# A change to a kernel

A Trainium2 kernel in raw Bass. Each change is traced through the code before it is run; then its result is given, and at the end why.

## The inputs

From the reference program:

~~~python
kernel_name = 'mk_hybrid_d2_jaxref_r8_10b596'
~~~

The reference program's inputs, by name, type and shape:

~~~text
L0_attn_a_x: float32 [1, 2048, 128]
L0_attn_a_W_in: float32 [3072, 128]
L0_attn_a_b_in: float32 [3072]
L0_attn_a_W_out: float32 [128, 1024]
L0_attn_a_b_out: float32 [128]
L0_attn_b_qkv_w: float32 [384, 128]
L0_attn_b_qkv_b: float32 [384]
L0_attn_b_kn_g: float32 [8]
L0_attn_b_kn_b: float32 [8]
L0_attn_b_vn_g: float32 [8]
L0_attn_b_vn_b: float32 [8]
L0_attn_b_temperature: float32 [16, 1, 1]
L0_attn_b_attn_bias: float32 [16, 8, 8]
L0_attn_b_p1_w: float32 [128, 128]
L0_attn_b_p1_b: float32 [128]
L0_attn_b_p2_w: float32 [128, 128]
L0_attn_b_p2_b: float32 [128]
L0_ffn_gate_w1: float32 [128, 128]
L0_ffn_gate_b1: float32 [128]
L0_ffn_gate_w2: float32 [8, 128]
L0_ffn_gate_b2: float32 [8]
L0_ffn_W1: float32 [512, 128]
L0_ffn_b1: float32 [512]
L0_ffn_W2: float32 [128, 512]
L0_ffn_b2: float32 [128]
L0_ffn_TW1: float32 [8, 512, 128]
L0_ffn_Tb1: float32 [8, 512]
L0_ffn_TW2: float32 [8, 128, 512]
L0_ffn_Tb2: float32 [8, 128]
L1_attn_a_Wq: float32 [128, 128]
L1_attn_a_bq: float32 [128]
L1_attn_a_Wk: float32 [128, 128]
L1_attn_a_bk: float32 [128]
L1_attn_a_Wv: float32 [128, 128]
L1_attn_a_bv: float32 [128]
L1_attn_a_Wo: float32 [128, 128]
L1_attn_a_bo: float32 [128]
L1_attn_b_ln_g: float32 [128]
L1_attn_b_ln_b: float32 [128]
L1_attn_b_qkv_w: float32 [384, 128]
L1_attn_b_qkv_b: float32 [384]
L1_attn_b_gate_w: float32 [128, 128]
L1_attn_b_gate_b: float32 [128]
L1_attn_b_proj_w: float32 [128, 128]
L1_attn_b_proj_b: float32 [128]
L1_ffn_W_r: float32 [128, 128]
L1_ffn_W_k: float32 [128, 128]
L1_ffn_W_v: float32 [128, 128]
L1_ffn_mu_r: float32 [128]
L1_ffn_mu_k: float32 [128]
~~~

## The kernel

This version passes the check below. Parts that the changes do not touch are left out, as marked.

~~~python
from contextlib import ExitStack
import numpy as np
import concourse.bass as bass
from concourse import mybir
ALU = mybir.AluOpType
ACT = mybir.ActivationFunctionType
AX_X = mybir.AxisListType.X
F32 = mybir.dt.float32
F32R = mybir.dt.float32r
BF16 = mybir.dt.bfloat16
P = 128
T = 2048
CW = 512
NC = T // CW
NT = T // P
EPS = 1e-5
HEADS = 16
class Scope:
    def __init__(self, nc, stack, prefix):
        self.nc, self.stack, self.prefix = nc, stack, prefix
    def sb(self, name, shape, dt=F32):
        return self.stack.enter_context(self.nc.sbuf_tensor(f"{self.prefix}_{name}", shape, dt))
    def ps(self, name, shape, dt=F32):
        return self.stack.enter_context(self.nc.psum_tensor(f"{self.prefix}_{name}", shape, dt))
    def sem(self, name):
        return self.stack.enter_context(self.nc.semaphore(f"{self.prefix}_{name}"))
def chunk(c):
    return slice(c * CW, (c + 1) * CW)
def tile(t):
    return slice(t * P, (t + 1) * P)
class Norm:
    def __init__(self, scope):
        self.mean, self.centred, self.squared, self.var, self.std, self.diag, self.spread, self.out, self.recip = (
            scope.sem(n) for n in ("mean", "centred", "squared", "var", "std", "diag", "spread", "out", "recip"))
        self.runs = 0
def layernorm(nc, norm, const, x, out):
    b = NC * norm.runs
    norm.runs += 1
    with ExitStack() as stack:
# ... lines 40 to 47 left out
        with nc.Block(no_gpsimd_drain=True) as block:
            @block.tensor
            def _(pe):
                def variances(c):
                    pe.wait_ge(norm.squared, b + c + 1)
                    for j in range(4):
                        last = nc.tensor.matmul(var[:, c, j:j + 1], sq[:, tile(4 * c + j)], const["mean"][:, 0:1],
# ... lines 55 to 58 left out
                    nc.tensor.matmul(spread[:, c], const["ones"][:], diag[:, c].rearrange("p j q -> p (j q)"),
                                     start=True, stop=True).then_inc(norm.spread, 1)
                for c in range(NC):
                    nc.tensor.matmul(spread[:, c], const["mean"][:], x[:, chunk(c)],
                                     start=True, stop=True).then_inc(norm.mean, 1)
# ... lines 64 to 69 left out
            def _(act):
# ... lines 71 to 73 left out
                def root(c):
                    act.wait_ge(norm.var, b + c + 1)
                    nc.scalar.activation(std[:, c], var[:, c, 0:4], ACT.Sqrt, bias=const["eps"][:]).then_inc(norm.std, 1)
# ... lines 77 to 82 left out
            def _(dve):
                def diagonal(c):
# ... lines 85 to 87 left out
                    nc.vector.tensor_tensor(diag[:, c], const["ident"][:, None, :].broadcast_to([P, 4, P]),
                                            rstd[:, c, :, None].broadcast_to([P, 4, P]),
                                            ALU.mult).then_inc(norm.diag, 1)
                def scale(c):
                    dve.wait_ge(norm.spread, b + c + 1)
                    dve.wait_ge(norm.centred, b + c + 1)
                    nc.vector.tensor_tensor(out[:, chunk(c)], spread[:, c], cen[:, chunk(c)],
                                            ALU.mult).then_inc(norm.out, 1)
                for c in range(NC):
                    dve.wait_ge(norm.mean, b + c + 1)
                    nc.vector.tensor_tensor(cen[:, chunk(c)], x[:, chunk(c)], spread[:, c],
                                            ALU.subtract).then_inc(norm.centred, 1)
                diagonal(0)
                for c in range(1, NC):
                    diagonal(c)
                    scale(c - 1)
                scale(NC - 1)
KD = 64
PAIRS = HEADS * KD // P
SLOTS = 3
PROBS = 7
# ... lines 109 to 118 stand in the diff
    return ("turn", "act", p, c)
def last_maximum(p, c):
    return maxima(p, c)[-1]
def attention_schedule():
    ahead = {}
# ... lines 124 to 146 stand in the diff
            plan.append(("score", "act") + steps[i])
        if LAG <= i < len(steps) + LAG:
            plan.append(("value", None) + steps[i - LAG])
        if chunk_end(i - DEN_LAG):
            plan.append(("den", "act") + steps[i - DEN_LAG][:2])
        if chunk_end(i - OUT_LAG):
            plan.append(("out", "dve") + steps[i - OUT_LAG][:2])
        if i < len(steps):
            plan += ahead.get(steps[i], [])
    return plan
def added_with(step):
    p, c, kt = step
    return (p, c, 1) if c and kt == 0 else step
INCREMENTS = {
# ... lines 161 to 169 stand in the diff
    "added": lambda s: 1 if s[0] == "value" and added_with(s[2:]) == s[2:] else 0,
    "y_done": lambda s: 1 if s[0] == "den" else 0,
}
class Counts:
    def __init__(self, plan):
        self.at = {step: i for i, step in enumerate(plan)}
        self.sums = {}
        for sem, inc in INCREMENTS.items():
            total = 0
            self.sums[sem] = []
            for step in plan:
                total += inc(step)
                self.sums[sem].append(total)
    def after(self, sem, step):
        return self.sums[sem][self.at[step]]
def attention_a(nc, const, x, n, w_pairs, bias_pairs, value_bias, out_bias, trig):
    plan = attention_schedule()
    fills = [s for s in plan if s[1]]
    fill_no = {s: i for i, s in enumerate(fills)}
    scores = [s for s in plan if s[0] == "score"]
    score_no = {s[2:]: i for i, s in enumerate(scores)}
    after = Counts(plan).after
    def first(c, kt):
        return max(0, kt - 4 * c) * P
    def chunk_before(p, c, back):
        i = NC * p + c - back
# ... lines 196 to 214 stand in the diff
        rows = s.sb("max_rows", [8, 2, P], F32R)
        probs = s.sb("probs", [P, PROBS, 2, CW])
        den = s.sb("den", [P, 2, 2, CW])
        zero = s.sb("zero", [P, 2])
        log_den = s.sb("log_den", [P, CW])
        rden = s.sb("rden", [P, CW])
        yv = s.sb("attended", [P, 2, CW])
        slot = s.ps("slot", [P, SLOTS, 2, CW])
        acc_y = s.ps("acc_y", [P, 2, CW])
        loaded = s.sem("weights_loaded")
        out_loaded = s.sem("out_weights_and_bias_loaded")
# ... lines 226 to 232 stand in the diff
        max_done = s.sem("max_done")
        row_loaded = s.sem("max_rows_loaded")
        value_done = s.sem("value_products")
        added = s.sem("den_added")
        rden_done = s.sem("rden_done")
# ... lines 238 to 244 stand in the diff
            return probs[:, score_no[step] % PROBS]
        with nc.Block(no_gpsimd_drain=True) as block:
# ... lines 247 to 269 stand in the diff
                        sp.wait_ge(dve_read, after("dve_read", step))
                        sp.wait_ge(loaded, 48 * (p + 1))
                        load(p + 1)
                    elif kind == "out" and step[3] == NC - 1 and p + 1 < PAIRS:
                        sp.wait_ge(filled, after("filled", step))
# ... lines 275 to 281 stand in the diff
                        no = fill_no[step]
                        if no >= SLOTS:
                            old = fills[no - SLOTS]
                            if old[1] == "dve":
                                pe.wait_ge(dve_read, after("dve_read", old))
                            else:
# ... lines 288 to 318 stand in the diff
                        last = nc.tensor.transpose(sl[0:8, 0, 0:P], mx[:, c].rearrange("p h j -> p (h j)"),
                                                   const["ident"][:])
                    elif kind == "score":
# ... lines 322 to 340 stand in the diff
                        if kt == 0 and chunk_before(p, c, 2):
                            pe.wait_ge(y_done, after("y_done", ("den", "act") + chunk_before(p, c, 2)))
                        if kt == 4 * c:
                            pe.wait_ge(dve_read, after("dve_read", ("v", "dve", p, c)))
                        a = first(c, kt)
                        for h in range(2):
                            last = nc.tensor.matmul(acc_y[KD * h:KD * h + KD, c % 2, a:],
                                                    v[:, kt, KD * h:KD * h + KD], probs_of(step[2:])[:, h, a:],
                                                    start=(kt == 0), stop=(kt == 4 * c + 3))
                        last.then_inc(value_done, 1)
                    elif kind == "den":
                        c = step[3]
                        pe.wait_ge(added, after("added", ("value", None, p, c, 4 * c + 3)))
                        for h in range(2):
                            last = nc.tensor.matmul(sl[KD * h:KD * h + KD, 0], const["ones"][:, 0:KD], den[:, c % 2, h],
                                                    start=True, stop=True)
                    elif kind == "out":
                        c = step[3]
                        if c == 0:
                            pe.wait_ge(out_loaded, 16 + 16 * (p + 1))
                        pe.wait_ge(y_done, after("y_done", ("den", "act", p, c)))
                        last = nc.tensor.matmul(sl[:, 0], wo[:], yv[:, c % 2], start=True, stop=True)
                    if step[1]:
                        last.then_inc(filled, 1)
            @block.scalar
            def _(act):
                nc.scalar.preload_act_table_set("natural_log_exp_and_others")
# ... lines 368 to 383 stand in the diff
                    if kind == "turn":
                        c = step[3]
                        act.wait_ge(filled, after("filled", step))
                        if chunk_before(p, c, 2):
                            act.wait_ge(row_loaded, after("row_loaded", turn(*chunk_before(p, c, 2))))
                        nc.scalar.activation(rows[:, c % 2], sl[0:8, 0, 0:P], ACT.Copy,
                                             scale=-1.0).then_inc(act_read, 1)
                    elif kind == "den":
                        c = step[3]
                        act.wait_ge(filled, after("filled", step))
                        nc.scalar.activation(log_den[:], sl[:, 0], ACT.Ln).then_inc(act_read, 1)
                        act.wait_ge(act_read, after("act_read", step))
                        if chunk_before(p, c, 1):
                            act.wait_ge(y_done, after("y_done", ("den", "act") + chunk_before(p, c, 1)))
                        nc.scalar.activation(rden[:], log_den[:], ACT.Exp, scale=-1.0).then_inc(rden_done, 1)
                    else:
                        c, kt = step[3:]
                        act.wait_ge(filled, after("filled", step))
                        no = score_no[step[2:]]
                        if no >= PROBS:
                            old = scores[no - PROBS][2:]
                            act.wait_ge(value_done, after("value_done", ("value", None) + old))
                            act.wait_ge(added, after("added", ("value", None) + added_with(old)))
                        a = first(c, kt)
                        nc.scalar.activation(probs_of(step[2:])[:, :, a:], sl[:, :, a:], ACT.Exp,
                                             scale=1.0 / 8.0).then_inc(act_read, 1)
# ... lines 410 to 416 stand in the diff
                    if INCREMENTS["added"](step):
                        c, kt = step[3:]
                        pool.wait_ge(lo_done, subtractions)
                        if adds:
                            pool.wait_ge(added, adds)
                        adds += 1
                        pool.wait_ge(act_read, after("act_read", ("score", "act", p, c, kt)))
                        a = first(c, kt)
                        src = probs_of(step[2:])[:, :, a:]
                        dst = den[:, c % 2, :, a:]
                        if kt <= 1 and chunk_before(p, c, 2):
                            pool.wait_ge(filled, after("filled", ("den", "act") + chunk_before(p, c, 2)))
                        if kt == 0:
                            nc.gpsimd.tensor_tensor(dst, src, zero[:, :, None].broadcast_to([P, 2, CW]),
                                                    ALU.add).then_inc(added, 1)
                        elif c and kt == 1:
                            nc.gpsimd.tensor_tensor(dst, probs_of((p, c, 0)), src, ALU.add).then_inc(added, 1)
# ... lines 434 to 458 stand in the diff
                    if kind == "den":
                        c = step[3]
# ... lines 461 to 485 stand in the diff
                        nc.vector.tensor_tensor(v[:, 4 * c:4 * c + 4], sl[:, 0].rearrange("p (t e) -> p t e", e=P),
                                                vbias[:, None, :].broadcast_to([P, 4, P]), ALU.add).then_inc(dve_read, 1)
                    elif kind == "max":
                        qt, g = step[3:]
                        c, j = qt // 4, qt % 4
                        keys = min(CW, (qt + 1) * P - g * CW)
                        dve.wait_ge(filled, after("filled", step))
                        o = part[:, c, :, j, g:g + 1] if c else mx[:, c, :, j:j + 1]
                        nc.vector.tensor_reduce(o, sl[:, :, 0:keys], AX_X, ALU.max).then_inc(dve_read, 1)
                        if step == last_maximum(p, c):
                            dve.wait_ge(dve_read, after("dve_read", step))
# ... lines 497 to 501 left out
                    elif kind == "out":
                        c = step[3]
                        dve.wait_ge(filled, after("filled", step))
                        nc.vector.tensor_tensor(x[:, chunk(c)], sl[:, 0], x[:, chunk(c)], ALU.add).then_inc(dve_read, 1)
                dve.wait_ge(dve_read, after("dve_read", fills[-1]))
                nc.vector.tensor_scalar(x[:], x[:], obias[:, 0:1], None, ALU.add).then_inc(x_biased, 1)
HD = P // HEADS
# ... lines 509 to 516 left out
def project_narrow(nc, n, wq, wk, wv, bq, bk, bv, q_stack, q_cleared, scratch, k_scratch, v_scratch):
    with ExitStack() as stack:
        s = Scope(nc, stack, "ph")
        full = s.sb("full", [P, 2, T])
# ... lines 521 to 528 left out
        hi_done = s.sem("hi_done")
        rest_done = s.sem("rest_done")
        mid_done = s.sem("mid_done")
        lo_done = s.sem("lo_done")
# ... lines 533 to 535 left out
        items = [(w, c) for c in range(NC) for w in range(2)]
        def stack_rows(eng, w, j):
            eng.wait_ge(stored[j], 32)
            src = scratch[w, j].rearrange("(pair par d) x -> par d pair x", par=2, d=HD)
            for t, term in enumerate(TERMS):
                if term[w] == j:
                    for par in range(2):
                        r = slice(64 * par + HD * t, 64 * par + HD * t + HD)
                        dst = q_stack[r] if w == 0 else k_scratch[par][HD * t:HD * t + HD]
                        eng.dma_start(dst, src[par]).then_inc(stacked[w], 16)
        with nc.Block(no_gpsimd_drain=True) as block:
            @block.tensor
            def _(pe):
# ... lines 549 to 551 left out
                for g in range(4):
                    pe.wait_ge(full_done, g + 1)
                    for j in range(4):
                        last = nc.tensor.matmul(acc[:, g, tile(j)], n[:, tile(4 * g + j)], wv, start=True, stop=True)
                    last.then_inc(projected, 1)
            @block.vector
            def _(dve):
# ... lines 559 to 573 left out
                for g in range(4):
                    dve.wait_ge(projected, 8 + g + 1)
                    for r in range(QUADS):
                        src = acc[:, g].rearrange("p (t j r d) -> p t j r d", t=4, j=4, r=4)[:, :, :, r]
# ... lines 578 to 606 left out
def softmax_over_heads(nc, const, x, att, q_stack, k_scratch, v_scratch, w_out, b_out):
# ... lines 608 to 610 left out
    SLOTS = 3
    K_BUFS = 3
# ... lines 613 to 629 left out
        mx = s.sb("maxima", [P, 2, CW], BF16)
# ... lines 631 to 703 left out
                            last = nc.tensor.matmul(sl[:, e], const["neg_ident_bf"][:], mx[:, g % 2],
                                                    start=maxima_first, stop=not maxima_first)
# ... lines 706 to 744 left out
                        nc.tensor.matmul(total[:], const["ident"][:], part[:, i], start=(i == 3), stop=False)
# ... lines 746 to 748 left out
                        last = nc.tensor.matmul(total[:], const["ident"][:], part[:, i], start=False, stop=(i == 2))
# ... lines 750 to 825 left out
                def maxima(g):
                    dve.wait_ge(read, number["R", g, SL - 1] + 1)
                    if g >= 2:
                        dve.wait_ge(filled, number["E", g - 2, SL - 1] + 1)
                    r = rounded[:, g % 2]
                    for k, m in enumerate((8, 4, 2, 1)):
                        if k:
                            dve.wait_ge(tree, 4 * g + k)
                        o = r[:, 0:m] if m > 1 else mx[:, g % 2:g % 2 + 1]
                        nc.vector.tensor_tensor(o, r[:, 0:m], r[:, m:2 * m], ALU.max).then_inc(tree, 1)
# ... lines 836 to 946 left out
                nc.vector.tensor_scalar(spread[:], const["ones"][:], rmean[:, 1:2], None, ALU.mult).then_inc(averaged, 1)
# ... lines 948 to 980 left out
        old = s.sb("before", [P, 2, T])
# ... lines 982 to 1033 left out
GH = HEADS
# ... lines 1035 to 1041 left out
        mean = s.sb("mean", [P, NT, 2, GH])
# ... lines 1043 to 1054 left out
        step = s.sem("norm_steps")
# ... lines 1056 to 1192 left out
        items = [(m, c) for c in range(NC) for m in range(2)]
# ... lines 1194 to 1200 left out
                    nc.tensor.matmul(ps[:, c], const["mean"][:], gate[:, chunk(c)], start=True, stop=True).then_inc(mean_ps, 1)
# ... lines 1202 to 1252 left out
def linear_attention(nc, const, x, q, k, v_ext, w, vec):
    with ExitStack() as stack:
# ... lines 1255 to 1264 left out
        qk = s.ps("qk", [P, 4, CW])
# ... lines 1266 to 1272 left out
        turned = s.sem("k_turned")
        tok_in = s.sem("k_tok_in")
        masked = s.sem("masked")
# ... lines 1276 to 1294 left out
        with nc.Block(no_gpsimd_drain=True) as block:
            @block.gpsimd
            def _(pool):
                nc.gpsimd.memset(v_pad[:], 0.0).then_inc(cleared, 1)
                pool.wait_ge(cleared, 1)
                def emit(step, base):
# ... lines 1301 to 1308 left out
                    for r in range(4):
                        src = v_ext[:, bass.ts(t, 1), 0:P].rearrange("p o (j r d) -> p (o j) r d", j=4, r=4)[:, :, r]
# ... lines 1311 to 1313 left out
            def _(pe):
                pe.wait_ge(cleared, 1)
                def emit(step, base):
                    if has(step, base, 1):
# ... lines 1318 to 1323 left out
                        for g in range(4):
                            last = nc.tensor.matmul(qk[:, g], k_tile[:, b], q_spread[:, b, 4 * g:4 * g + 4]
                                                    .rearrange("p h q -> p (h q)"), start=True, stop=True)
                        last.then_inc(qk_ps, 1)
                        nc.tensor.transpose(kt_ps[:, 0:P], k_tile[:, b], const["ident"][:]).then_inc(turned, 1)
                    if has(step, base, 0):
# ... lines 1330 to 1337 left out
                        for m in range(2):
                            for pos in range(HEADS):
# ... lines 1340 to 1342 left out
                                last = nc.tensor.matmul(nd_ps[32 * j:32 * j + 32, b, tile(m)], lhs, prod[:, b, h],
# ... lines 1344 to 1355 left out
            def _(act):
                def emit(step, base):
                    if has(step, base, 0):
# ... lines 1359 to 1361 left out
                        nc.scalar.activation(nd[:, 1, bass.ts(t, P)], nd_ps[:, b, tile(1)], ACT.Identity,
                                             bias=const["eps"][:]).then_inc(nd_out, 1)
# ... lines 1364 to 1371 left out
            def _(dve):
                nc.vector.memset(state[:, 0], 0.0).then_inc(st_out, 1)
                def spread_q(t, b):
                    if not (isinstance(t, int) and t < 2):
                        dve.wait_ge(qk_ps, t - 1)
                    nc.vector.tensor_tensor(q_spread[:, b], q[:, bass.ts(t, P)][:, None, :].broadcast_to([P, HEADS, P]),
                                            w["head_cols"][:, :, None].broadcast_to([P, HEADS, P]),
                                            ALU.mult).then_inc(spread, 1)
                spread_q(0, 0)
                def emit(step, base):
                    if has(step, base, 2):
                        spread_q(base + step + 2, step % 2)
                    if has(step, base, 1):
# ... lines 1385 to 1388 left out
                        nc.vector.tensor_tensor(prod[:, b], qk[:].rearrange("p g (h q) -> p (g h) q", h=4),
                                                const["causal"][:, None, :].broadcast_to([P, HEADS, P]),
                                                ALU.mult).then_inc(masked, 1)
                    if has(step, base, 0) and has(step, base, 1):
                        t, b = base + step, step % 2
                        dve.wait_ge(st_done, t + 1)
                        nc.vector.tensor_tensor(state[:, 1 - b], st_ps[:, 0:2 * P], w["head_mask2"],
                                                ALU.mult).then_inc(st_out, 1)
                loop(dve, emit)
                for c in range(NC):
# ... lines 1399 to 1401 left out
                    nc.vector.tensor_tensor(att[:, chunk(c)], nd[:, 0, chunk(c)], rden[:, chunk(c)],
                                            ALU.mult).then_inc(scaled, 1)
# ... lines 1404 to 1407 left out
class Loads:
    def __init__(self, nc, scope, dram, names, label):
        self.nc, self.dram, self.names = nc, dram, names
        self.sem = scope.sem(f"{label}_loaded")
        self.tiles = {k: scope.sb(f"w_{k}", list(dram[k].shape), dram[k].dtype) for k in names}
    def start(self):
        with self.nc.Block(no_gpsimd_drain=True) as block:
            @block.sync
            def _(sp):
                for k in self.names:
                    sp.dma_start(self.tiles[k][:], self.dram[k]).then_inc(self.sem, 16)
    def finish(self):
        with self.nc.Block(no_gpsimd_drain=True) as block:
            @block.sync
# ... lines 1422 to 1428 stand in the diff
    v_scratch = nc.dram_tensor("v_scratch", (P, NT, HEADS * 32), F32, kind="Internal").ap()
    with ExitStack() as stack:
        s = Scope(nc, stack, "net")
        x = s.sb("x", [P, T])
        n_pad = s.sb("normed", [P, T + 1])
        n = n_pad[:, 1:T + 1]
# ... lines 1435 to 1441 left out
        with nc.Block(no_gpsimd_drain=True) as block:
            @block.sync
            def _(sp):
                sp.dma_start(x[:], dram["x"]).then_inc(x_loaded, 16)
                sp.wait_ge(x_loaded, 16)
# ... lines 1447 to 1453 left out
        with ExitStack() as inner:
            trig = Loads(nc, Scope(nc, inner, "trig"), dram, ("trig",), "trig")
# ... lines 1456 to 1460 left out
        with ExitStack() as inner:
            weights = Loads(nc, Scope(nc, inner, "l0"), dram,
# ... lines 1463 to 1480 left out
        with ExitStack() as inner:
            si = Scope(nc, inner, "l1a")
            weights = Loads(nc, si, dram, ("hs_w", "hs_vec", "hs_v_b"), "l1a")
# ... lines 1484 to 1492 left out
            hw, hv = w["hs_w"], w["hs_vec"]
# ... lines 1494 to 1496 left out
        with ExitStack() as inner:
            si = Scope(nc, inner, "l1b")
            weights = Loads(nc, si, dram, ("mix_w", "mix_mu", "la_w", "la_vec", "la_v_b", "la_mask", "la_head_cols",
# ... lines 1500 to 1524 left out
        with nc.Block(no_gpsimd_drain=True) as block:
            @block.sync
            def _(sp):
                sp.dma_start(out, x[:]).then_inc(stored, 16)
                sp.wait_ge(stored, 16)
def shape_constants():
    f, b = np.float32, mybir.dt.np(BF16)
    masked = -1e30
    heads = np.kron(np.eye(HEADS), np.ones((HD, HD))).astype(f)
# ... lines 1534 to 1539 stand in the diff
    sin, cos = np.sin(angle).astype(f).T, np.cos(angle).astype(f).T
# ... lines 1541 to 1550 stand in the diff
def lay_out(a):
    d = shape_constants()
    heads = d.pop("heads")
    rows = lambda r: np.broadcast_to(r, (P,) + r.shape)
    cols = lambda *v: np.stack(v, 1)
    weights = lambda *w: np.concatenate([m.T for m in w], 1)
# ... lines 1557 to 1567 stand in the diff
    d["aa_bias"] = cols(*biases)
    d["aa_value_bias"] = rows(b[2 * hw:])
    d["aa_out_bias"] = a["L0_attn_a_b_out"][:, None]
    f = {k[len("L0_ffn_"):]: v for k, v in a.items() if k.startswith("L0_ffn_")}
    down = lambda m: m.T.reshape(FT, P, P).transpose(1, 0, 2).reshape(P, FF)
    d["ff_gate1"], d["ff_gate2"], d["ff_gate_b2"] = f["gate_w1"].T, f["gate_w2"].T, rows(f["gate_b2"])
    d["ff_vec"] = cols(f["gate_b1"], *f["b1"].reshape(FT, P), f["b2"])
    d["ff_tb"] = np.concatenate([f["Tb1"].T.reshape(FT, P, EXPERTS), f["Tb2"].T[None]], 0).transpose(1, 0, 2)
    d["ff_w1"], d["ff_w2"] = f["W1"].T, down(f["W2"])
    d["ff_tw1"] = f["TW1"].transpose(2, 0, 1).reshape(P, EXPERTS * FF)
# ... lines 1578 to 1582 left out
    bias = np.zeros((P, P), c["attn_bias"].dtype)
# ... lines 1584 to 1598 left out
def kernel(**inputs):
# ... lines 1600 to 1603 left out
    dram = {k: nc.dram_tensor(f"in_{k}", v.shape, mybir.dt.from_np(v.dtype), kind="ExternalInput").ap()
# ... lines 1605 to 1609 left out
~~~

## The check

Each version is built for the chip and then run in the instruction-level simulator with its race detector on. The run must end, and the outputs must be finite and agree with the reference within bounds. A version can fail by a data race, a semaphore race, a deadlock, NaN or inf, wrong values, a read of memory that it has not written, or a refusal by the build. The simulator fills memory that was never written with NaN and refuses most reads of bytes that still belong to an earlier tile.

## Change 1, to the kernel above

~~~diff
--- before.py
+++ after.py
@@ -109,10 +109,10 @@
 LAG = 2
 DEN_LAG = LAG + 2
 OUT_LAG = LAG + 4
-PAIR_COLS = 6 * P
-def prepare(p, c):
-    return [("rope", "dve", p, 1, c), ("rope", "dve", p, 0, c), ("v", "dve", p, c), ("hi", None, p, 1, c),
-            ("hi", None, p, 0, c), ("lo", None, p, 1, c), ("lo", None, p, 0, c)]
+PAIR_COLS = 4 * P
+def prepare(p, c, at=(0, 0, 0, 0, 0)):
+    return list(zip(at, [("rope", "dve", p, c), ("v", "dve", p, c), ("turned", None, p, c), ("hi", None, p, c),
+                         ("lo", None, p, c)]))
 def maxima(p, c):
     return [("max", "dve", p, qt, g) for qt in range(4 * c, 4 * c + 4) for g in range(c + 1)]
 def turn(p, c):
@@ -124,23 +124,26 @@
     def place(p, c, kts, items):
         for k, item in enumerate(items):
             ahead.setdefault((p, c, kts[k * len(kts) // len(items)]), []).append(item)
+    def place_each(p, c, items):
+        for kt, item in items:
+            place(p, c, [kt], [item])
     for p in range(PAIRS):
-        place(p, 0, range(0, 4), prepare(p, 2))
         if p:
             place(p, 0, [1], [turn(p, 1)])
-        place(p, 1, range(0, 5), maxima(p, 2))
-        place(p, 1, range(4, 8), prepare(p, 3))
-        place(p, 1, [6], [turn(p, 2)])
+        place_each(p, 0, prepare(p, 2, (0, 1, 2, 3, 3)))
+        place(p, 1, [5], [turn(p, 2)])
+        place(p, 1, range(0, 4), maxima(p, 2))
+        place_each(p, 1, prepare(p, 3, (3, 4, 5, 6, 6)))
+        place(p, 2, [9], [turn(p, 3)])
         place(p, 2, range(0, 8), maxima(p, 3))
-        place(p, 2, [10], [turn(p, 3)])
         if p + 1 < PAIRS:
-            place(p, 3, range(4, 8), prepare(p + 1, 0))
-            place(p, 3, range(8, 10), maxima(p + 1, 0))
-            place(p, 3, range(9, 11), prepare(p + 1, 1))
+            place_each(p, 3, prepare(p + 1, 0, (4, 5, 6, 7, 7)))
+            place_each(p, 3, prepare(p + 1, 1, (8, 9, 10, 11, 11)))
             place(p, 3, [11], [turn(p + 1, 0)])
+            place(p, 3, range(9, 11), maxima(p + 1, 0))
             place(p, 3, range(12, 16), maxima(p + 1, 1))
     steps = [(p, c, kt) for p in range(PAIRS) for c in range(NC) for kt in range(4 * c + 4)]
-    plan = prepare(0, 0) + prepare(0, 1) + maxima(0, 0) + [turn(0, 0)] + maxima(0, 1) + [turn(0, 1)]
+    plan = [item for c in range(2) for _, item in prepare(0, c)] + maxima(0, 0) + [turn(0, 0)] + maxima(0, 1) + [turn(0, 1)]
     chunk_end = lambda i: i >= 0 and i < len(steps) and steps[i][2] == 4 * steps[i][1] + 3
     for i in range(len(steps) + OUT_LAG):
         if i < len(steps):
@@ -161,9 +164,11 @@
     "filled": lambda s: 1 if s[1] else 0,
     "dve_read": lambda s: 1 if s[1] == "dve" else 0,
     "act_read": lambda s: 1 if s[1] == "act" else 0,
-    "rotated": lambda s: 1 if s[0] == "rope" else 0,
-    "hi_done": lambda s: 4 if s[0] == "hi" else 0,
-    "lo_done": lambda s: 2 if s[0] == "lo" else 0,
+    "parted": lambda s: 3 if s[0] == "rope" else 0,
+    "swapped": lambda s: 64 if s[0] == "rope" else 0,
+    "rotated": lambda s: 1 if s[0] == "turned" else 0,
+    "hi_done": lambda s: 1 if s[0] == "hi" else 0,
+    "lo_done": lambda s: 1 if s[0] == "lo" else 0,
     "max_done": lambda s: 1 if s[0] == "max" and s == last_maximum(s[2], s[3] // 4) else 0,
     "row_loaded": lambda s: 32 if s[0] == "turn" else 0,
     "value_done": lambda s: 1 if s[0] == "value" else 0,
@@ -196,19 +201,20 @@
         return (i // NC, i % NC) if i >= 0 else None
     with ExitStack() as stack:
         s = Scope(nc, stack, "aa")
-        w = s.sb("weights", [P, 5 * P])
+        w = s.sb("weights", [P, 3 * P])
         wo = s.sb("out_weights", [P, P])
-        bias = s.sb("bias", [P, 4])
+        bias = s.sb("bias", [P, 2])
         vbias = s.sb("value_bias", [P, P])
         cos, sin = trig[:, 0], trig[:, 1]
         obias = s.sb("out_bias", [P, 1])
-        t1 = s.sb("turned", [P, 2, CW])
-        t2 = s.sb("straight", [P, 2, CW])
+        straight = s.sb("straight", [P, 2, CW])
+        across = s.sb("across", [P, 2, CW])
+        swap = s.sb("across_swapped", [P, 2, CW])
         y = s.sb("rotated", [P, 2, CW])
-        q_hi = [s.sb(f"q_hi{h}", [P, T], F32R) for h in range(2)]
-        q_lo = [s.sb(f"q_lo{h}", [KD + 1, T], F32R) for h in range(2)]
-        k_st = [s.sb(f"k_stack{h}", [P, T], F32R) for h in range(2)]
-        k_one = [s.sb(f"k_one{h}", [KD + 1, T], F32R) for h in range(2)]
+        hi = s.sb("hi", [P, 2, T], F32R)
+        lo = s.sb("lo", [P, 2, T], F32R)
+        less = s.sb("less_max", [P, T], F32R)
+        one_row = s.sb("one_row", [P, P], F32R)
         v = s.sb("values", [P, NT, P])
         part = s.sb("part_max", [P, NC, 2, 4, NC])
         mx = s.sb("maxima", [P, NC, 2, 4])
@@ -226,7 +232,8 @@
         filled = s.sem("slots_filled")
         dve_read = s.sem("slots_read_dve")
         act_read = s.sem("slots_read_act")
-        turned = s.sem("rope_turned")
+        parted = s.sem("rope_products")
+        swapped = s.sem("rope_swapped")
         rotated = s.sem("rope_rotated")
         hi_done = s.sem("hi_written")
         lo_done = s.sem("lo_written")
@@ -238,7 +245,7 @@
         y_done = s.sem("attended_done")
         prepared = s.sem("ones_and_zeros_prepared")
         x_biased = s.sem("x_biased")
-        hi_rows = {0: slice(0, KD), 1: slice(KD, P)}
+        rows_of = (slice(0, KD), slice(KD, P))
         def slot_of(step):
             return slot[:, fill_no[step] % SLOTS]
         def probs_of(step):
@@ -247,23 +254,32 @@
             @block.sync
             def _(sp):
                 def load(p):
-                    sp.dma_start(w[:], w_pairs[:, PAIR_COLS * p:PAIR_COLS * p + 5 * P]).then_inc(loaded, 16)
-                    sp.dma_start(bias[:], bias_pairs[:, 4 * p:4 * p + 4]).then_inc(loaded, 16)
+                    sp.dma_start(w[:], w_pairs[:, PAIR_COLS * p:PAIR_COLS * p + 3 * P]).then_inc(loaded, 16)
+                    sp.dma_start(bias[:], bias_pairs[:, 2 * p:2 * p + 2]).then_inc(loaded, 16)
                     sp.dma_start(vbias[:], value_bias[:, tile(p)]).then_inc(loaded, 16)
                 def load_out(p):
-                    sp.dma_start(wo[:], w_pairs[:, PAIR_COLS * p + 5 * P:PAIR_COLS * (p + 1)]).then_inc(out_loaded, 16)
+                    sp.dma_start(wo[:], w_pairs[:, PAIR_COLS * p + 3 * P:PAIR_COLS * (p + 1)]).then_inc(out_loaded, 16)
                 load(0)
                 sp.dma_start(obias[:], out_bias).then_inc(out_loaded, 16)
                 load_out(0)
+                sp.wait_ge(prepared, 4)
                 for step in plan:
                     kind, p = step[0], step[2]
-                    if kind == "turn":
+                    if kind == "rope":
+                        c = step[3]
+                        sp.wait_ge(parted, after("parted", step) - 1)
+                        if chunk_before(p, c, 1):
+                            sp.wait_ge(rotated, after("rotated", ("turned", None) + chunk_before(p, c, 1)))
+                        for block in range(4):
+                            to, of = 32 * block, 32 * (block ^ 1)
+                            sp.dma_start(swap[to:to + 32], across[of:of + 32]).then_inc(swapped, 16)
+                    elif kind == "turn":
                         c = step[3]
                         sp.wait_ge(act_read, after("act_read", step))
                         if chunk_before(p, c, 1):
                             sp.wait_ge(row_loaded, after("row_loaded", step) - 32)
                         for h in range(2):
-                            dst = q_lo[h][KD:KD + 1, chunk(c)].rearrange("o (j q) -> o j q", j=4)
+                            dst = less[KD * h:KD * h + 1, chunk(c)].rearrange("o (j q) -> o j q", j=4)
                             sp.dma_start(dst.bitcast(F32), rows[4 * h:4 * h + 4, c % 2, :].bitcast(F32))\
                                 .then_inc(row_loaded, 16)
                     elif kind == "v" and step[3] == NC - 1 and p + 1 < PAIRS:
@@ -275,7 +291,14 @@
                         load_out(p + 1)
             @block.tensor
             def _(pe):
-                pe.wait_ge(prepared, 3)
+                pe.wait_ge(prepared, 6)
+                def add_mask(o, mask):
+                    for half in range(2):
+                        for h in range(2):
+                            r = rows_of[h]
+                            last = nc.tensor.matmul(o[:, h], const["ident_halves"][r, half], mask[r, half],
+                                                    start=False, stop=(half == 1))
+                    return last
                 for step in plan:
                     kind, p = step[0], step[2]
                     if step[1]:
@@ -288,31 +311,29 @@
                                 pe.wait_ge(act_read, after("act_read", old))
                         sl = slot_of(step)
                     if kind == "rope":
-                        which, c = step[3:]
-                        if c == 0 and which == 1:
+                        c = step[3]
+                        if c == 0:
                             pe.wait_ge(loaded, 48 * (p + 1))
-                        for b in range(2):
-                            last = nc.tensor.matmul(sl[:, b], w[:, tile(2 * which + b)], n[:, chunk(c)],
-                                                    start=True, stop=True)
+                        for which in range(2):
+                            last = nc.tensor.matmul(sl[:, which], w[:, tile(which)], n[:, chunk(c)], start=True, stop=True)
                     elif kind == "v":
                         c = step[3]
                         for j in range(4):
                             last = nc.tensor.matmul(sl[:, 0, tile(j)], n[:, tile(4 * c + j)],
-                                                    w[:, tile(4)], start=True, stop=True)
+                                                    w[:, tile(2)], start=True, stop=True)
                     elif kind == "max":
                         qt, g = step[3:]
                         if step == maxima(p, qt // 4)[0]:
-                            pe.wait_ge(hi_done, after("hi_done", ("hi", None, p, 0, qt // 4)))
+                            pe.wait_ge(hi_done, after("hi_done", ("hi", None, p, qt // 4)))
                         k0 = g * CW
                         m = min(CW, (qt + 1) * P - k0)
                         diagonal = k0 + m == (qt + 1) * P
                         for h in range(2):
-                            last = nc.tensor.matmul(sl[:, h, 0:m], q_hi[h][hi_rows[h], tile(qt)],
-                                                    k_st[h][hi_rows[h], k0:k0 + m], start=True, stop=not diagonal)
+                            r = rows_of[h]
+                            last = nc.tensor.matmul(sl[:, h, 0:m], hi[r, 0, tile(qt)], hi[r, 1, k0:k0 + m],
+                                                    start=True, stop=not diagonal)
                         if diagonal:
-                            for h in range(2):
-                                last = nc.tensor.matmul(sl[:, h, m - P:m], const["ident_bf"][:],
-                                                        const["mask_q"][:], start=False, stop=True)
+                            last = add_mask(sl[:, :, m - P:m], const["mask_q"])
                     elif kind == "turn":
                         c = step[3]
                         pe.wait_ge(max_done, after("max_done", last_maximum(p, c)))
@@ -322,19 +343,20 @@
                         c, kt = step[3:]
                         if kt == 0:
                             pe.wait_ge(row_loaded, after("row_loaded", turn(p, c)))
-                            pe.wait_ge(lo_done, after("lo_done", ("lo", None, p, 0, c)))
+                            pe.wait_ge(lo_done, after("lo_done", ("lo", None, p, c)))
                         a = first(c, kt)
-                        q0 = c * CW + a
-                        m = CW - a
+                        q = slice(c * CW + a, (c + 1) * CW)
                         diagonal = kt >= 4 * c
+                        for n_part, (k_part, q_part) in enumerate(((hi, hi), (lo, hi), (hi, lo))):
+                            for h in range(2):
+                                r = rows_of[h]
+                                nc.tensor.matmul(sl[:, h, a:], k_part[r, 1, tile(kt)], q_part[r, 0, q],
+                                                 start=(n_part == 0), stop=False)
                         for h in range(2):
-                            nc.tensor.matmul(sl[:, h, a:], k_st[h][:, tile(kt)], q_hi[h][:, q0:q0 + m],
-                                             start=True, stop=False)
-                            last = nc.tensor.matmul(sl[:, h, a:], k_one[h][:, tile(kt)], q_lo[h][:, q0:q0 + m],
+                            last = nc.tensor.matmul(sl[:, h, a:], one_row[rows_of[h]], less[rows_of[h], q],
                                                     start=False, stop=not diagonal)
-                            if diagonal:
-                                last = nc.tensor.matmul(sl[:, h, a:a + P], const["ident_bf"][:],
-                                                        const["mask_k"][:], start=False, stop=True)
+                        if diagonal:
+                            last = add_mask(sl[:, :, a:a + P], const["mask_k"])
                     elif kind == "value":
                         c, kt = step[3:]
                         pe.wait_ge(act_read, after("act_read", ("score", "act", p, c, kt)))
@@ -368,16 +390,9 @@
                 for step in plan:
                     kind, p = step[0], step[2]
                     if kind == "hi":
-                        which, c = step[3:]
-                        act.wait_ge(rotated, after("rotated", ("rope", "dve", p, which, c)))
-                        for h in range(2):
-                            src = y[KD * h:KD * h + KD, which]
-                            if which == 0:
-                                outs = (q_hi[h][0:KD, chunk(c)], q_hi[h][KD:P, chunk(c)])
-                            else:
-                                outs = (k_st[h][hi_rows[h], chunk(c)], k_one[h][0:KD, chunk(c)])
-                            for o in outs:
-                                nc.scalar.activation(o, src, ACT.Copy).then_inc(hi_done, 1)
+                        c = step[3]
+                        act.wait_ge(rotated, after("rotated", ("turned", None, p, c)))
+                        nc.scalar.activation(hi[:, :, chunk(c)], y[:], ACT.Copy).then_inc(hi_done, 1)
                     if step[1] != "act":
                         continue
                     sl = slot_of(step)
@@ -410,7 +425,7 @@
             @block.gpsimd
             def _(pool):
                 nc.gpsimd.memset(zero[:], 0.0).then_inc(prepared, 1)
-                pool.wait_ge(prepared, 3)
+                pool.wait_ge(prepared, 6)
                 adds = subtractions = 0
                 for step in plan:
                     kind, p = step[0], step[2]
@@ -434,25 +449,22 @@
                         else:
                             nc.gpsimd.tensor_tensor(dst, dst, src, ALU.add).then_inc(added, 1)
                     elif kind == "lo":
-                        which, c = step[3:]
+                        c = step[3]
                         if adds:
                             pool.wait_ge(added, adds)
-                        for h in range(2):
-                            if subtractions:
-                                pool.wait_ge(lo_done, subtractions)
-                            subtractions += 1
-                            pool.wait_ge(hi_done, after("hi_done", ("hi", None, p, which, c)))
-                            if which == 0:
-                                r = slice(KD * h, KD * h + KD)
-                                src_hi, o = q_hi[h][r, chunk(c)], q_lo[h][0:KD, chunk(c)]
-                            else:
-                                src_hi, o = k_st[h][hi_rows[h], chunk(c)], k_st[h][hi_rows[1 - h], chunk(c)]
-                            nc.gpsimd.tensor_tensor(o, y[KD * h:KD * h + KD, which], src_hi.bitcast(F32),
-                                                    ALU.subtract).then_inc(lo_done, 1)
+                        if subtractions:
+                            pool.wait_ge(lo_done, subtractions)
+                        subtractions += 1
+                        pool.wait_ge(hi_done, after("hi_done", ("hi", None, p, c)))
+                        nc.gpsimd.tensor_tensor(lo[:, :, chunk(c)], y[:], hi[:, :, chunk(c)].bitcast(F32),
+                                                ALU.subtract).then_inc(lo_done, 1)
             @block.vector
             def _(dve):
+                nc.vector.memset(less[:].bitcast(F32), 0.0).then_inc(prepared, 1)
+                nc.vector.memset(one_row[:].bitcast(F32), 0.0).then_inc(prepared, 1)
+                dve.wait_ge(prepared, 2)
                 for h in range(2):
-                    nc.vector.memset(k_one[h][KD:KD + 1, :].bitcast(F32), 1.0).then_inc(prepared, 1)
+                    nc.vector.memset(one_row[KD * h:KD * h + 1, :].bitcast(F32), 1.0).then_inc(prepared, 1)
                 dve.wait_ge(out_loaded, 32)
                 for step in plan:
                     kind, p = step[0], step[2]
@@ -461,25 +473,30 @@
                         dve.wait_ge(rden_done, after("y_done", step))
                         dve.wait_ge(value_done, after("value_done", ("value", None, p, c, 4 * c + 3)))
                         nc.vector.tensor_tensor(yv[:, c % 2], acc_y[:, c % 2], rden[:], ALU.mult).then_inc(y_done, 1)
+                    if kind == "turned":
+                        c = step[3]
+                        dve.wait_ge(swapped, after("swapped", ("rope", "dve", p, c)))
+                        dve.wait_ge(dve_read, after("dve_read", ("rope", "dve", p, c)))
+                        dve.wait_ge(parted, after("parted", ("rope", "dve", p, c)))
+                        if chunk_before(p, c, 1):
+                            dve.wait_ge(hi_done, after("hi_done", ("hi", None) + chunk_before(p, c, 1)))
+                            dve.wait_ge(lo_done, after("lo_done", ("lo", None) + chunk_before(p, c, 1)))
+                        nc.vector.tensor_tensor(y[:], straight[:], swap[:], ALU.add).then_inc(rotated, 1)
                     if step[1] != "dve":
                         continue
                     sl = slot_of(step)
                     if kind == "rope":
-                        which, c = step[3:]
-                        if c == 0 and which == 1:
+                        c = step[3]
+                        if c == 0:
                             dve.wait_ge(loaded, 48 * (p + 1))
                         dve.wait_ge(filled, after("filled", step))
-                        nc.vector.scalar_tensor_tensor(t1[:, which], sl[:, 1], bias[:, 2 * which + 1:2 * which + 2],
-                                                       cos[:, chunk(c)], ALU.add, ALU.mult).then_inc(turned, 1)
-                        nc.vector.scalar_tensor_tensor(t2[:, which], sl[:, 0], bias[:, 2 * which:2 * which + 1],
-                                                       sin[:, chunk(c)], ALU.add, ALU.mult).then_inc(dve_read, 1)
-                        dve.wait_ge(turned, after("rotated", step))
-                        dve.wait_ge(dve_read, after("dve_read", step))
-                        old = chunk_before(p, c, 1)
-                        if old:
-                            dve.wait_ge(hi_done, after("hi_done", ("hi", None, old[0], which, old[1])))
-                            dve.wait_ge(lo_done, after("lo_done", ("lo", None, old[0], which, old[1])))
-                        nc.vector.tensor_tensor(y[:, which], t1[:, which], t2[:, which], ALU.add).then_inc(rotated, 1)
+                        for which in range(2):
+                            nc.vector.scalar_tensor_tensor(across[:, which], sl[:, which], bias[:, which:which + 1],
+                                                           sin[:, chunk(c)], ALU.add, ALU.mult).then_inc(parted, 1)
+                        for which in range(2):
+                            last = nc.vector.scalar_tensor_tensor(straight[:, which], sl[:, which],
+                                                                  bias[:, which:which + 1], cos[:, chunk(c)],
+                                                                  ALU.add, ALU.mult).then_inc((parted, dve_read)[which], 1)
                     elif kind == "v":
                         c = step[3]
                         dve.wait_ge(filled, after("filled", step))
@@ -1422,7 +1439,7 @@
             def _(sp):
                 sp.wait_ge(self.sem, 16 * len(self.names))
         return self.tiles
-CONST_NAMES = ("mean", "ones", "ident", "eps", "causal", "ident_bf", "neg_ident_bf", "mask_q", "mask_k", "zeros_bf")
+CONST_NAMES = ("mean", "ones", "ident", "eps", "causal", "ident_halves", "neg_ident_bf", "mask_q", "mask_k", "zeros_bf")
 def build(nc, dram, out):
     part_scratch = nc.dram_tensor("part_scratch", (2, PARTS, P, T), BF16, kind="Internal").ap()
     k_scratch = nc.dram_tensor("k_scratch", (2, KROWS, PAIRS_H, T), BF16, kind="Internal").ap()
@@ -1534,6 +1551,7 @@
     ones_pad = np.zeros((P, HEADS, 32), f)
     for pos in range(HEADS):
         ones_pad[:, pos, HD * (pos // 4):HD * (pos // 4) + HD] = 1
+    halves = lambda m: np.stack([np.concatenate([m[r:r + KD]] * 2, 0) for r in (0, KD)], 1).astype(b)
     half = KD // 2
     theta = (f(1.0) * f(10000.0) ** (np.arange(half, dtype=f) / f(half - 1))).astype(f)
     angle = (np.arange(T, dtype=f)[:, None] / theta[None]).astype(f)
@@ -1541,10 +1559,10 @@
     return {
         "mean": np.full((P, P), 1.0 / P, f), "ones": np.ones((P, P), f), "ident": np.eye(P, dtype=f),
         "eps": np.full((P, 1), EPS, f), "causal": np.triu(np.ones((P, P), f)),
-        "ident_bf": np.eye(P).astype(b), "neg_ident_bf": (-np.eye(P)).astype(b),
-        "mask_q": np.triu(np.full((P, P), masked), 1).astype(b), "mask_k": np.tril(np.full((P, P), masked), -1).astype(b),
+        "ident_halves": halves(np.eye(P)), "neg_ident_bf": (-np.eye(P)).astype(b),
+        "mask_q": halves(np.triu(np.full((P, P), masked), 1)), "mask_k": halves(np.tril(np.full((P, P), masked), -1)),
         "zeros_bf": np.zeros((P, 2 * P), b),
-        "trig": np.stack([np.concatenate([cos] * 4, 0), np.concatenate([sin, -sin, sin, -sin], 0)], 1),
+        "trig": np.stack([np.concatenate([cos] * 4, 0), np.concatenate([-sin, sin, -sin, sin], 0)], 1),
         "heads": heads, "la_mask": np.concatenate([heads, heads], 1),
         "la_head_cols": np.repeat(np.eye(HEADS, dtype=f), HD, 0), "la_ones_pad": ones_pad,
     }
@@ -1557,11 +1575,10 @@
     d["x"] = a["L0_attn_a_x"][0].T
     w, b, w_out = a["L0_attn_a_W_in"], a["L0_attn_a_b_in"], a["L0_attn_a_W_out"]
     hw = HEADS * KD
-    swap = np.arange(hw).reshape(HEADS, 2, KD // 2)[:, ::-1].reshape(-1)
     pairs, biases = [], []
     for p in range(PAIRS):
         r = slice(P * p, P * p + P)
-        qk = [(w[o:o + hw][i], b[o:o + hw][i]) for o in (0, hw) for i in (np.arange(hw)[r], swap[r])]
+        qk = [(w[o:o + hw][r], b[o:o + hw][r]) for o in (0, hw)]
         pairs += [m.T for m, _ in qk] + [w[2 * hw:][r].T, w_out[:, r].T]
         biases += [v for _, v in qk]
     d["aa_pairs"] = np.concatenate(pairs, 1)
~~~

### Trace

1. Hunks in order.
- Constants: `PAIR_COLS` goes from 6P to 4P; `prepare` now yields rope, v, turned, hi, lo.
- Schedule: `place_each` and new kt positions for preparation, maxima and turns.
- `INCREMENTS`: `parted` 3 and `swapped` 64 per rope, `rotated` 1 per turned, `hi_done` and `lo_done` 1 each.
- Buffers: `w` [P,3P], `bias` [P,2], `straight`, `across`, `swap`, `hi`, `lo`, `less`, `one_row`.
- SP: four swap DMAs per rope, `sp.wait_ge(prepared, 4)`, turn DMAs into `less`.
- PE: `pe.wait_ge(prepared, 6)`, `add_mask`, both rope operands in one slot, split-precision score matmuls.
- ACT: one hi copy. Pool: `pool.wait_ge(prepared, 6)`, one lo subtraction.
- DVE: memsets of `less` and `one_row`, a turned step, a rope step of four products.
- Host: `ident_halves`, halved masks, sign flip in `trig`, unswapped pairs.

2. Rope handoff. DVE issues across0, across1, straight0 on `parted` and straight1 on `dve_read`. For the first rope `after("parted")` is 3, so SP waits for 2, both `across` writes. For the second it waits for 5. All `parted` increments come from the one DVE queue, whose order is strict FIFO, so 2 means the two across products. That handoff closes.

3. Can two ropes' DMAs share `swapped` wrongly? Rope 0 adds 4×16 = 64. Rope 1's DMAs wait on `rotated` of the chunk before, and that add ran only after `dve.wait_ge(swapped, 64)`. No two ropes' DMAs overlap, so 128 is reached only by the second set. The same wait protects `across` from being overwritten, since rope(c+1) follows turned(c) in every placement: 0/2, 3/5, 4/6 and 8/10.

4. Is `y` overwritten early? Turned waits `hi_done` and `lo_done` of the previous chunk; both readers are named. `straight` is covered for the read by `parted` 3 and `dve_read` after the rope.

5. Does hi(p+1,0) overwrite keys still in use? It stands at (p,3,7). Score steps 0 to 3 read k tiles 0 to 3. ACT has already waited `filled` for score (p,3,7), and matmuls complete in program order, so those reads are over. hi(p+1,1) at kt 11 writes tiles 4 to 7, likewise past. lo follows hi through `hi_done`. hi(p,2) at (p,0,3) and hi(p,3) at (p,1,6) follow all of the previous pair's scores.

6. Values. Old weights put the swap in the projection. Now across = (q+bias)·sin, then 32-row blocks are exchanged. Row 0 needs its partner times the old +sin; the partner is in block 1, which now holds +sin. Block 1 needs −sin, and block 0 holds −sin. The signs agree. `add_mask` sums two 64-row identity halves, each giving half of the 128 rows: ident rows 0-63 with mask rows 0-63, then 64-127. That equals the old mask matmul. Score = k_hi·q_hi + k_lo·q_hi + k_hi·q_lo plus row term; `one_row` has 1 at rows 0 and 64 and `less` holds −max there. Sound.

7. Space: weights, bias and the four T-wide stacks of the old form total more than the new `hi`, `lo`, `less`, `one_row`. Old stacks: 8×8 KiB = 64 KiB; new: 16+16+8+0.5 = 40.5 KiB. `swap` adds 4 KiB. Shrinks overall.

8. Now the count on `prepared`. Increments in the attention block:
- Pool: `nc.gpsimd.memset(zero[:], 0.0).then_inc(prepared, 1)`: 1.
- DVE: `less` memset: 1; `one_row` memset: 1.
- DVE: `for h in range(2): nc.vector.memset(one_row[KD * h:KD * h + 1, :]...).then_inc(prepared, 1)`: 2.
The sum is 5. The old version had 1 + 2 = 3 and waited for 3. The new waits in PE and Pool are for 6.

9. Could a sixth increment sit in unseen lines? The SP, PE, ACT and Pool bodies are printed or in the diff. On DVE only lines 497 to 501 are missing, inside the `max` branch. That branch first waits for `filled` of a max slot, which PE can produce only after its `prepared` wait. Even an increment there would come too late to start PE. No loop repeats the memsets.

10. Follow the stall. `prepared` stops at 5. SP passes its wait for 4, enters rope 0 and waits for `parted` 2. DVE passes `out_loaded` 32 and `loaded` 48, then waits for `filled` 1. PE stands at `prepared` 6 before any matmul, Pool at 6, ACT at `rotated` 1. No engine can move. This holds on every schedule.

11. The smaller waits on the same semaphore. `dve.wait_ge(prepared, 2)` is meant to cover the `less` and `one_row` memsets, but Pool's zero memset also counts. Pool + `less` reaches 2 with `one_row` perhaps in flight, so the row memset of 1.0 may not be ordered after the zero fill by this wait. The queue is FIFO and a DRAIN separates DVE ops, yet a semaphore-based detector may report the ambiguous wait or the write pair. SP's wait for 4 is similarly met while the fifth increment is pending; whichever unordered Pool increment is counted, 4 needs at least three DVE ones, so `less` is complete there.

12. Weighing. The shortage of 5 against 6 stops the kernel regardless of timing. The ambiguous wait for 2 could be reported sooner, as a semaphore race or a data race on `one_row`, but that depends on how unordered increments are judged. The remaining rewrite holds in its mask and score values. The forecast is a hang with PE and Pool waiting for a sixth increment of `prepared`, with the semaphore race as the main alternative.

Verdict before the run: it deadlocks (chance of passing: 3 in 100).

### Result

The version failed with a semaphore race.

~~~text
SemaphoreRace: DVE (I-10157) waits for semaphore $140 aa_ones_and_zeros_prepared >= 2, which can be met by Pool (I-8805) (incremented it to 1), DVE (I-10154) (incremented it to 2) and also by DVE (I-10154) (incremented it to 2), DVE (I-10155) (incremented it to 3): on hardware the wait may pass after either.
~~~

## Why change 1 failed

Another version passed the same check. Against the failing version:

~~~diff
--- before.py
+++ after.py
@@ -232,6 +232,7 @@
         filled = s.sem("slots_filled")
         dve_read = s.sem("slots_read_dve")
         act_read = s.sem("slots_read_act")
+        zeroed = s.sem("zero_cleared")
         parted = s.sem("rope_products")
         swapped = s.sem("rope_swapped")
         rotated = s.sem("rope_rotated")
@@ -291,7 +292,7 @@
                         load_out(p + 1)
             @block.tensor
             def _(pe):
-                pe.wait_ge(prepared, 6)
+                pe.wait_ge(prepared, 4)
                 def add_mask(o, mask):
                     for half in range(2):
                         for h in range(2):
@@ -424,8 +425,8 @@
                                              scale=1.0 / 8.0).then_inc(act_read, 1)
             @block.gpsimd
             def _(pool):
-                nc.gpsimd.memset(zero[:], 0.0).then_inc(prepared, 1)
-                pool.wait_ge(prepared, 6)
+                nc.gpsimd.memset(zero[:], 0.0).then_inc(zeroed, 1)
+                pool.wait_ge(zeroed, 1)
                 adds = subtractions = 0
                 for step in plan:
                     kind, p = step[0], step[2]
@@ -490,12 +491,14 @@
                         if c == 0:
                             dve.wait_ge(loaded, 48 * (p + 1))
                         dve.wait_ge(filled, after("filled", step))
+                        if chunk_before(p, c, 1):
+                            dve.wait_ge(rotated, after("rotated", ("turned", None) + chunk_before(p, c, 1)))
                         for which in range(2):
                             nc.vector.scalar_tensor_tensor(across[:, which], sl[:, which], bias[:, which:which + 1],
-                                                           sin[:, chunk(c)], ALU.add, ALU.mult).then_inc(parted, 1)
+                                                           cos[:, chunk(c)], ALU.add, ALU.mult).then_inc(parted, 1)
                         for which in range(2):
                             last = nc.vector.scalar_tensor_tensor(straight[:, which], sl[:, which],
-                                                                  bias[:, which:which + 1], cos[:, chunk(c)],
+                                                                  bias[:, which:which + 1], sin[:, chunk(c)],
                                                                   ALU.add, ALU.mult).then_inc((parted, dve_read)[which], 1)
                     elif kind == "v":
                         c = step[3]
@@ -1562,7 +1565,7 @@
         "ident_halves": halves(np.eye(P)), "neg_ident_bf": (-np.eye(P)).astype(b),
         "mask_q": halves(np.triu(np.full((P, P), masked), 1)), "mask_k": halves(np.tril(np.full((P, P), masked), -1)),
         "zeros_bf": np.zeros((P, 2 * P), b),
-        "trig": np.stack([np.concatenate([cos] * 4, 0), np.concatenate([-sin, sin, -sin, sin], 0)], 1),
+        "trig": np.stack([np.concatenate([cos] * 4, 0), np.concatenate([sin, -sin, sin, -sin], 0)], 1),
         "heads": heads, "la_mask": np.concatenate([heads, heads], 1),
         "la_head_cols": np.repeat(np.eye(HEADS, dtype=f), HD, 0), "la_ones_pad": ones_pad,
     }
~~~

The deciding rule is in the message: a wait must not be reachable through different sets of unordered increments. Pool runs `nc.gpsimd.memset(zero[:], 0.0).then_inc(prepared, 1)`. DVE clears `less` and `one_row`, each adding 1, and then executes `dve.wait_ge(prepared, 2)`, meant to cover both clears.

Nothing orders Pool against DVE. The value 2 can be Pool plus the `less` clear (I-8805, I-10154), with the `one_row` clear (likely I-10155) unfinished, or both DVE clears. That ambiguous wait is the reported race, met at the start of DVE's stream.

The repair gives Pool its own semaphore: `.then_inc(zeroed, 1)` and `pool.wait_ge(zeroed, 1)`. Only DVE then increments `prepared`, so 2 means both clears. This cures the race. The new `pe.wait_ge(prepared, 4)` matches the four DVE increments.

On a chip the wait can really pass early, letting a 1.0 row memset follow an unfinished zero fill on the same engine. The Trainium skill says DRAIN is no visibility fence, but harm from this race is unclear. The printed code also supplies 5 increments against waits for 6, so a chip would hang in any case (not run).

The trace in hindsight. Step 12 went wrong. It ranked the certain shortage of 5 against 6 above the race that step 11 had already found in `dve.wait_ge(prepared, 2)`. It treated the detector's judgement as doubtful, although Pool and DVE increments are visibly unordered and that wait precedes any stall: DVE reaches it before `out_loaded` or `filled`. The hang count itself stands. The passing version has neither fault.

The rope part of step 6 is false; its mask and score parts hold. The old code multiplies the swapped projection `sl[:, 1]` by `cos` and the straight one by `sin`. The failing version multiplies `across` by `sin` and `straight` by `cos`. With blocks q0, q1, block 0 was q1·cos + q0·sin and becomes q0·cos + q1·sin, which reverses the relative rotation in the scores: wrong values, not run. The repair restores `cos` for `across`, `sin` for `straight` and the old signs in `trig`.

Step 11 is right that `less` is complete when SP's wait for 4 passes, but that wait is still ambiguous: Pool and three DVE increments meet it, or four DVE ones.

To carry over. When one setup semaphore collects increments from two engines, check every wait below the full total for other increments that can meet it, and rank such a wait ahead of a later stall. When a product is moved across a swap, compare which factor goes with which term, not only the signs.
